# A change to a kernel

A Trainium2 kernel in raw Bass. Each change is traced through the code before it is run; then its result is given, and at the end why.

## The inputs

The reference program's inputs, by name, type and shape:

~~~text
dense_ctx: float32 [512, 16]
ids: int32 [512, 32]
tbl_0: float32 [1250, 32]
tbl_1: float32 [1250, 32]
tbl_2: float32 [1000, 32]
tbl_3: float32 [1000, 32]
tbl_4: float32 [1000, 32]
tbl_5: float32 [1000, 32]
tbl_6: float32 [12500, 32]
tbl_7: float32 [1250, 32]
tbl_8: float32 [125000, 32]
tbl_9: float32 [1000, 32]
tbl_10: float32 [1250, 32]
tbl_11: float32 [1250, 32]
tbl_12: float32 [125000, 32]
tbl_13: float32 [125000, 32]
tbl_14: float32 [1000, 32]
tbl_15: float32 [1250, 32]
tbl_16: float32 [1250, 32]
tbl_17: float32 [1250, 32]
tbl_18: float32 [1000, 32]
tbl_19: float32 [12500, 32]
tbl_20: float32 [12500, 32]
tbl_21: float32 [1000, 32]
tbl_22: float32 [1250, 32]
tbl_23: float32 [1000, 32]
tbl_24: float32 [12500, 32]
tbl_25: float32 [1250, 32]
tbl_26: float32 [1250, 32]
tbl_27: float32 [1000, 32]
tbl_28: float32 [1000, 32]
tbl_29: float32 [12500, 32]
tbl_30: float32 [125000, 32]
tbl_31: float32 [1000, 32]
W_top1: float32 [145, 512]
b_top1: float32 [512]
W_top2: float32 [512, 256]
b_top2: float32 [256]
W_top3: float32 [256, 1]
L0_rec_W0: float32 [128, 1024]
L0_rec_b0: float32 [128]
L0_rec_W1: float32 [128, 2048]
L0_rec_b1: float32 [128]
L0_rec_W2: float32 [1, 2048]
L0_rec_b2: float32 [1]
~~~

## The kernel

This version passes the check below.

~~~python
from contextlib import ExitStack
import concourse.bass as bass
from concourse import mybir
F32 = mybir.dt.float32
F32R = mybir.dt.float32r
I32 = mybir.dt.int32
ALU = mybir.AluOpType
ACT = mybir.ActivationFunctionType
AX = mybir.AxisListType
B, F, D = 512, 32, 32
H = 64
O = 2 * H
NDENSE = 16
U1, U2 = 512, 256
P = 128
NT = B // P
DC = 8
KC = D // DC
NCH = NT * KC
C = P * DC
HC = C // 2
Q4 = C // 4
G4 = P // F
NS = F // G4
SLO = NS // 2
RING = 2
SRING = 2
PAIRS0 = SLO // 2
PAIRS1 = NS // 2
PAIRS = PAIRS0 + PAIRS1
XQR = 4
def build(nc, tables, ids, dense_t, w0a, w0b, w0r, w1, w2, bias_cin, b2, wt1a, wt1b, bt1, wt2, bt2, wt3,
          ident_in, ones_in, mask_in, y_out):
    scratch = nc.dram_tensor("x_fields", (NCH, 2 * F, C), F32).ap()
    with ExitStack() as ctx:
        def sb(name, shape, dt=F32):
            return ctx.enter_context(nc.sbuf_tensor(name, shape, dt))
        def ps(name, shape):
            return ctx.enter_context(nc.psum_tensor(name, shape, F32))
        def sem(name):
            return ctx.enter_context(nc.semaphore(name))
        ids_sb = sb("ids_sb", [P, F], I32)
        gathered = sb("gathered", [P, F, D])
        emb = sb("emb", [P, 2, DC, G4, F])
        x4 = sb("x4", [P, 2, C])
        xs_lo = sb("xs_lo", [P, 2, SLO, C])
        xs_hi = sb("xs_hi", [P, SLO, C])
        x16 = sb("x16", [F, 2, C])
        xq = sb("xq", [P, XQR, Q4])
        hid = sb("hid", [P, 2, 2, C])
        prod = sb("prod", [P, RING, 2, C])
        raw = sb("raw", [P, 2, C])
        part_hi = sb("part_hi", [P, SRING, 2, C], F32R)
        part_lo = sb("part_lo", [P, SRING, 2, C], F32R)
        prod16 = sb("prod16", [2 * F, HC])
        direct = sb("direct", [P, 2, C])
        h1 = sb("h1", [P, C])
        qprod = sb("qprod", [P, Q4])
        z2 = sb("z2", [4, KC, Q4])
        dsum = sb("dsum", [P, KC, P])
        z2sum = sb("z2sum", [4, F])
        feat = sb("feat", [P, B])
        feat_small = sb("feat_small", [4 + NDENSE, B])
        emb_shift = hid[:].rearrange("p s v (d m) -> p (s v) d m", m=P)
        hid1 = x4[:].rearrange("p s (i b) -> p (s i) b", b=B)
        hid2 = hid[:, 0, 0, :].rearrange("p (i b) -> p i b", b=B)
        y_sb = sb("y_sb", [P, NT])
        w0_sb = sb("w0_sb", [P, SLO, O])
        w0b_sb = raw[:, 0, 0:SLO * O].rearrange("p (t o) -> p t o", o=O)
        w0r_sb = sb("w0r_sb", [2 * F, O])
        w1_sb = sb("w1_sb", [P, NS, O])
        w1_hi = sb("w1_hi", [P, NS, O], F32R)
        w1_lo = sb("w1_lo", [P, NS, O], F32R)
        w1b_sb = hid[:, 0, 0, :].rearrange("p (t o) -> p t o", o=O)
        w2_sb = sb("w2_sb", [P, F])
        bias_sb = sb("bias_sb", [P, 2])
        b2_sb = sb("b2_sb", [4, 1])
        wt1a_sb = sb("wt1a_sb", [P, U1])
        wt1b_sb = sb("wt1b_sb", [4 + NDENSE, U1])
        bt1_sb = sb("bt1_sb", [P, U1 // P])
        wt2_sb = sb("wt2_sb", [P, U1 // P, U2])
        bt2_sb = sb("bt2_sb", [P, U2 // P])
        wt3_sb = sb("wt3_sb", [P, U2 // P])
        ident = sb("ident", [P, P])
        ones = sb("ones", [P, 4])
        mask = sb("mask", [4, 4, F])
        z0_ps = ps("z0_ps", [P, 2, HC])
        z1_ps = ps("z1_ps", [P, 2, HC])
        t_ps = ps("t_ps", [P, DC // 2, P])
        q_ps = ps("q_ps", [P, 512])
        z0b_ps = ps("z0b_ps", [P, 2, HC])
        s_ps = z0b_ps[:, 0, :]
        s_w = sem("w_loaded")
        s_ids = sem("ids_loaded")
        s_gather = sem("rows_gathered")
        s_emb = sem("emb_ready")
        s_t = sem("transposed")
        s_x4 = sem("x4_ready")
        s_store = [sem(f"x_stored{i}") for i in range(2)]
        s_lo = [sem(f"lo_loaded{i}") for i in range(2)]
        s_hi = sem("hi_loaded")
        s_x16 = [sem(f"x16_loaded{i}") for i in range(2)]
        s_xq = [sem(f"xq_loaded{i}") for i in range(XQR)]
        s_lo_pair1 = sem("lo_pair1_loaded")
        s_shift = sem("emb_shifted")
        s_shift_t = sem("shift_transposed")
        s_fold = sem("w0_folded")
        s_prod = sem("prod_ready")
        s_used = sem("prod_used")
        s_raw = sem("raw_ready")
        s_part_hi = sem("part_hi_ready")
        s_part_lo = sem("part_lo_ready")
        s_parts_used = sem("parts_used")
        s_p16 = sem("prod16_ready")
        s_p16u = sem("prod16_used")
        s_hid = sem("hid_ready")
        s_z0e = sem("z0_copied")
        s_direct = sem("direct_ready")
        s_z1e = sem("z1_copied")
        s_q = sem("q_ready")
        s_qp = sem("qprod_ready")
        s_s = sem("s_ready")
        s_z2 = sem("z2_ready")
        s_dsum = sem("dsum_ready")
        s_z2s = sem("z2sum_ready")
        s_feat = sem("feat_ready")
        s_m1 = sem("tower1_ready")
        s_m1e = sem("tower1_copied")
        s_m2 = sem("tower2_ready")
        s_m2e = sem("tower2_copied")
        s_y = sem("y_ready")
        s_ye = sem("y_copied")
        s_out = sem("y_stored")
        s_table = sem("table_loaded")
        s_apart = sem("waits_apart")
        def pairs0(g, r, i):
            return i if isinstance(g, int) and KC * g + r == 0 else PAIRS * (KC * g + r - 1) + PAIRS0 + i
        def pairs1(g, r, i):
            last = isinstance(g, int) and KC * g + r == NCH - 1
            return PAIRS * (KC * g + r) + PAIRS0 + i + (0 if last else PAIRS0)
        def ring0(g, r, i):
            return (pairs0(0, r, i) if isinstance(g, int) and g == 0 else PAIRS * (r - 1) + PAIRS0 + i) % RING
        def ring1(g, r, i):
            return (pairs1(g, r, i) if isinstance(g, int) else pairs1(0, r, i)) % RING
        TB = [(0, B - P), (B - P, B)]
        def bank1(n, i):
            z0, z1 = ([z[:, j, :] for j in range(2)] for z in (z0_ps, z1_ps))
            more = [t_ps[:].rearrange("p d b -> p (d b)"), z0b_ps[:, 1, :]]
            return (more + z1 if n else z0 + more)[i]
        def bank2(n, i):
            return z0_ps[:, i, :]
        def z0_banks(g, r):
            return z0b_ps if isinstance(g, int) and g == 0 and r == 1 else z0_ps
        def reorder(eng, k):
            src = gathered[:, :, DC * k:DC * k + DC].rearrange("p f d -> p d f")
            eng.tensor_copy(emb[:, k % 2, :, :, :],
                            src.unsqueeze(2).broadcast_to([P, DC, G4, F])).then_inc(s_emb, 1)
        def t_bank(g, r, half):
            first = isinstance(g, int) and g == 0 and r < 2
            return q_ps[:].rearrange("p (d b) -> p d b", b=P) if first and half else t_ps[:]
        def wait_apart(eng, semaphore, value):
            eng.wait_ge(semaphore, value)
            eng.sem_inc(s_apart, 1)
        block = ctx.enter_context(nc.Block())
        def stages(eng, stage):
            stage(0, 0)
            stage(0, 1)
            with eng.Fori(0, NT - 1) as g:
                for r in range(2, 2 + KC):
                    stage(g, r)
            stage(NT - 1, 2)
            stage(NT - 1, 3)
        def after(g, r):
            last = isinstance(g, int) and g == NT - 1
            return not (isinstance(g, int) and g == 0 and r == 0), not (last and r == 3), not last
        @block.gpsimd
        def _(pool):
            def gather(g, first):
                pool.dma_start(ids_sb[:], ids[bass.ds(g, 1), :, :].rearrange("t p f -> (t p) f")).then_inc(s_ids, 16)
                wait_apart(pool, s_ids, 16 * (g + 1))
                if not first:
                    wait_apart(pool, s_emb, KC * g)
                for f in range(F):
                    pool.indirect_dma_start(
                        out=gathered[:, f, :], out_offset=None, in_=tables[f],
                        in_offset=bass.IndirectOffsetOnAxis(ap=ids_sb[:, f:f + 1], axis=0),
                    ).then_inc(s_gather, 16)
                wait_apart(pool, s_gather, 16 * F * (g + 1))
                if first:
                    wait_apart(pool, s_emb, 2)
                for k in range(2 if first else 0, KC):
                    wait_apart(pool, s_t, 2 * (KC * g + k - 1))
                    reorder(pool, k)
            gather(0, True)
            with pool.Fori(1, NT) as g:
                gather(g, False)
        @block.sync
        def _(sp):
            def shifted(c, at, tiles):
                row = scratch[bass.ds(c, 1), at:at + 1, 0:1]
                return bass.AP(row.tensor, row.offset, [[C, F], [G4 * C, tiles], [1, C]],
                               runtime_checks=row.runtime_checks)
            def store(g, k):
                c = KC * g + k
                wait_apart(sp, s_x4, 2 * (c + 1))
                sp.dma_start(stored(c), x4[0:2 * F, k % 2, :]).then_inc(s_store[k % 2], 16)
                wait_apart(sp, s_store[k % 2], 16 * ((KC // 2) * g + k // 2 + 1))
            def stored(c):
                return scratch[bass.ds(c, 1), :, :].rearrange("a m n -> (a m) n")
            def load_lo(c, p, lo, hi, loaded):
                for q in range(G4):
                    sp.dma_start(xs_lo[F * q:F * q + F, p, lo:hi, :],
                                 shifted(c, G4 * lo + q, hi - lo)).then_inc(loaded, 16)
            def load_x16(c, p):
                sp.dma_start(x16[:, p, :], stored(c)[F // 2:F // 2 + F, :]).then_inc(s_x16[p], 16)
            def spread(g, k):
                c = KC * g + k
                store(g, k)
                wait_apart(sp, s_prod, pairs1(g, k - 2, PAIRS1 // 2))
                load_lo(c, k % 2, 0, SLO, s_lo[k % 2])
                wait_apart(sp, s_p16, 2 * (c - 1))
                load_x16(c, k % 2)
                spread_q(g, k)
                spread_hi(g, k - 1)
            def spread_q(g, k):
                c = KC * g + k
                if not isinstance(g, int):
                    wait_apart(sp, s_qp, c - 3)
                for j in range(4):
                    sp.dma_start(xq[F * j:F * j + F, k, :], stored(c)[0:F, Q4 * j:Q4 * j + Q4]).then_inc(s_xq[k], 16)
            def spread_hi(g, r):
                c = KC * g + r
                if not isinstance(g, int) or c > 0:
                    wait_apart(sp, s_prod, pairs1(g, r - 1, PAIRS1))
                for q in range(G4):
                    sp.dma_start(xs_hi[F * q:F * q + F, :, :], shifted(c, G4 * SLO + q, SLO)).then_inc(s_hi, 16)
            store(0, 0)
            load_lo(0, 0, 2, SLO, s_lo_pair1)
            load_x16(0, 0)
            store(0, 1)
            load_lo(1, 1, 0, SLO, s_lo[1])
            load_x16(1, 1)
            load_lo(0, 0, 0, 2, s_lo[0])
            spread_hi(0, 0)
            spread_q(0, 0)
            spread_q(0, 1)
            for k in range(2, KC):
                spread(0, k)
            with sp.Fori(1, NT) as g:
                for k in range(KC):
                    spread(g, k)
            spread_hi(NT - 1, KC - 1)
            sp.wait_ge(s_ye, 1)
            sp.dma_start(y_out.rearrange("(p t) o -> p (t o)", t=NT), y_sb[:]).then_inc(s_out, 16)
            sp.wait_ge(s_out, 16)
        @block.scalar
        def _(act):
            loads = [(ident[:], ident_in), (w0_sb[:], w0a), (w0b_sb, w0b), (w0r_sb[:], w0r),
                     (bias_sb[:], bias_cin), (w1_sb[:], w1[:, 0, :, :]), (w1b_sb, w1[:, 1, :, :]), (w2_sb[H:P, :], w2), (b2_sb[:], b2),
                     (ones[:], ones_in), (mask[:], mask_in), (feat_small[4:4 + NDENSE, :], dense_t),
                     (wt1a_sb[:], wt1a), (wt1b_sb[:], wt1b), (bt1_sb[:], bt1), (wt2_sb[:], wt2),
                     (bt2_sb[:], bt2), (wt3_sb[:], wt3)]
            for dst, src in loads:
                act.dma_start(dst, src).then_inc(s_w, 16)
            def copy_x(g, r, half):
                c = KC * g + r
                act.wait_ge(s_t, 2 * c + half + 1)
                if half == 0 and not (isinstance(g, int) and g == 0 and r < 2):
                    act.wait_ge(s_p16, 2 * (c - 1))
                    act.wait_ge(s_store[r % 2], 16 * ((KC // 2) * g + r // 2))
                dst = x4[:, r % 2, :].rearrange("p (b d) -> p b d", d=DC)
                nc.scalar.activation(dst[:, :, half * DC // 2:(half + 1) * DC // 2],
                                     t_bank(g, r, half).rearrange("p d b -> p b d"), ACT.Copy).then_inc(s_x4, 1)
            def round_part(g, r, i):
                n = PAIRS1 * (KC * g + r) + i
                act.wait_ge(s_raw, n + 1)
                if not isinstance(n, int) or n >= SRING:
                    act.wait_ge(s_parts_used, n - SRING + 1)
                nc.scalar.activation(part_hi[:, i % SRING, :, :], raw[:], ACT.Copy).then_inc(s_part_hi, 1)
            def copy_z0(g, r, rounds):
                c = KC * g + r
                s = r % 2
                act.wait_ge(s_p16u, c + 1)
                if not (isinstance(g, int) and g == 0 and r < 2):
                    act.wait_ge(s_prod, pairs1(g, r - 2, PAIRS1))
                z = z0_banks(g, r)[:].rearrange("p h n -> p (h n)")
                def relu(out, lo, n):
                    return nc.scalar.activation(out, z[lo:lo + n, :], ACT.Relu, bias=bias_sb[lo:lo + n, 0:1])
                def variant_a():
                    relu(hid[0:H, s, 0, :], 0, H)
                    relu(hid[H:P, s, 0, :], 0, H).then_inc(s_hid, 1)
                def variant_b():
                    for q in range(G4):
                        last = relu(hid[F * q:F * q + F, s, 1, :], F * ((q + 1) % 2), F)
                    last.then_inc(s_hid, 1)
                if rounds:
                    variant_a()
                    round_part(g, r - 1, 1)
                    variant_b()
                else:
                    variant_b()
                    variant_a()
                if not (isinstance(g, int) and g == 0 and r < 2):
                    act.wait_ge(s_dsum, c - 1)
                relu(direct[H:P, s, :], H, H).then_inc(s_z0e, 1)
            def copy_z1(g, r):
                c = KC * g + r
                act.wait_ge(s_parts_used, PAIRS1 * (c + 1))
                z = z1_ps[:].rearrange("p h n -> p (h n)")
                nc.scalar.activation(direct[0:H, r % 2, :], z[0:H, :], ACT.Relu,
                                     bias=bias_sb[0:H, 1:2]).then_inc(s_direct, 1)
                if after(g, r)[0]:
                    act.wait_ge(s_q, c)
                nc.scalar.activation(h1[H:P, :], z[H:P, :], ACT.Relu, bias=bias_sb[H:P, 1:2]).then_inc(s_z1e, 1)
            def copy_z2(g, r):
                c = KC * g + r
                act.wait_ge(s_s, c + 1)
                if r % KC == 0 and not (isinstance(g, int) and g == 0 and r == 0):
                    act.wait_ge(s_z2s, g + r // KC)
                nc.scalar.activation(z2[:, r % KC, :], s_ps[0:4, 0:Q4], ACT.Relu,
                                     bias=b2_sb[:, 0:1]).then_inc(s_z2, 1)
            def copy_tower(n, bank, dst, width, bias, ready, copied):
                lo, hi = TB[n]
                for i in range(width // P):
                    act.wait_ge(ready, width // P * n + i + 1)
                    nc.scalar.activation(dst[:, i, lo:hi], bank(n, i)[:, lo:hi], ACT.Relu,
                                         bias=bias[:, i:i + 1]).then_inc(copied, 1)
            def stage(g, r):
                before, next1, next2 = after(g, r)
                if next1:
                    round_part(g, r, 0)
                if next2:
                    copy_x(g, r + 2, 0)
                if next1:
                    copy_z0(g, r + 1, True)
                else:
                    round_part(g, r, 1)
                    copy_tower(0, bank1, hid1, U1, bt1_sb, s_m1, s_m1e)
                if next2:
                    copy_x(g, r + 2, 1)
                for i in range(2, PAIRS1):
                    round_part(g, r, i)
                if before:
                    copy_z2(g, r - 1)
                if next1 and not next2:
                    round_part(g, r + 1, 0)
                copy_z1(g, r)
            act.wait_ge(s_w, 16 * len(loads))
            nc.scalar.activation(y_sb[:, 0:1], bias_sb[:, 0:1], ACT.Relu).then_inc(s_table, 1)
            for r in range(2):
                copy_x(0, r, 0)
                copy_x(0, r, 1)
            copy_z0(0, 0, False)
            stages(act, stage)
            copy_tower(0, bank2, hid2, U2, bt2_sb, s_m2, s_m2e)
            copy_z2(NT - 1, KC - 1)
            copy_tower(1, bank1, hid1, U1, bt1_sb, s_m1, s_m1e)
            copy_tower(1, bank2, hid2, U2, bt2_sb, s_m2, s_m2e)
            act.wait_ge(s_y, 1)
            nc.scalar.activation(y_sb[:], s_ps[:, 0:NT], ACT.Copy).then_inc(s_ye, 1)
        @block.vector
        def _(dve):
            dve.wait_ge(s_w, 16 * 18)
            for at in ((slice(F, 2 * F), slice(0, 1)), (slice(2 * F, P), slice(0, 1)), (slice(0, P), slice(1, SLO))):
                dve.tensor_tensor(w0_sb[at[0], at[1], :], w0_sb[at[0], at[1], :], w0b_sb[at[0], at[1], :],
                                  ALU.add).then_inc(s_fold, 1)
            dve.tensor_copy(w1_hi[:], w1b_sb).then_inc(s_fold, 1)
            dve.wait_ge(s_fold, 4)
            dve.tensor_tensor(w1_lo[:], w1b_sb, w1_hi[:], ALU.subtract).then_inc(s_fold, 1)
            dve.wait_ge(s_gather, 16 * F)
            reorder(dve, 0)
            dve.wait_ge(s_emb, 1)
            for t in range(2):
                row = emb[:, 0, :, t * G4 // F, t * G4:t * G4 + 1]
                fields = bass.AP(row.tensor, row.offset, [row.ap[0], [G4 * F, DC], [1, G4], [1, F]])
                dve.tensor_copy(emb_shift[:, t, :, :].rearrange("p d (q f) -> p d q f", f=F),
                                fields).then_inc(s_shift, 1)
            reorder(dve, 1)
            def pair(n, to, x0, x1):
                if not isinstance(n, int) or n >= RING:
                    dve.wait_ge(s_used, n - RING + 1)
                dve.tensor_tensor(prod[:, to, :, :], x0.unsqueeze(1).broadcast_to([P, 2, C]), x1,
                                  ALU.mult).then_inc(s_prod, 1)
            def layer0(g, r):
                c = KC * g + r
                s = r % 2
                dve.wait_ge(s_x4, 2 * (c + 1))
                if isinstance(g, int) and g == 0 and r == 0:
                    for t, tile in enumerate((z1_ps, z0b_ps)):
                        dve.wait_ge(s_shift_t, t + 1)
                        last = dve.tensor_tensor(
                            prod[:, 0, t, :].rearrange("p (b h d) -> p h d b", h=2, d=DC // 2),
                            x4[:, 0, :].rearrange("p (b h d) -> p h d b", h=2, d=DC // 2),
                            tile[:].rearrange("p h (d b) -> p h d b", b=P), ALU.mult)
                    last.then_inc(s_prod, 1)
                    dve.wait_ge(s_lo_pair1, 16 * G4)
                    pair(1, 1, x4[:, 0, :], xs_lo[:, 0, 2:4, :])
                else:
                    dve.wait_ge(s_lo[s], 16 * G4 * ((KC // 2) * g + r // 2 + 1))
                    for i in range(PAIRS0):
                        pair(pairs0(g, r, i), ring0(g, r, i), x4[:, s, :], xs_lo[:, s, 2 * i:2 * i + 2, :])
                dve.wait_ge(s_x16[s], 16 * ((KC // 2) * g + r // 2 + 1))
                if not (isinstance(g, int) and g == 0 and r == 0):
                    dve.wait_ge(s_p16u, c)
                for j in range(2):
                    last = dve.tensor_tensor(prod16[F * j:F * j + F, :], x4[0:F, s, HC * j:HC * j + HC],
                                             x16[:, s, HC * j:HC * j + HC], ALU.mult)
                    last.then_inc(s_p16, 1)
            def layer1(g, r, i, between=None):
                c = KC * g + r
                s = r % 2
                n = PAIRS1 * c + i
                if i == 0:
                    first = isinstance(g, int) and c == 0
                    dve.wait_ge(s_hid, 1 if first else 2 * c + 2)
                    if first:
                        dve.wait_ge(s_lo[0], 16 * G4)
                if i == PAIRS1 // 2:
                    dve.wait_ge(s_hi, 16 * G4 * (c + 1))
                t = 2 * i
                xs = xs_lo[:, s, t:t + 2, :] if t < SLO else xs_hi[:, t - SLO:t - SLO + 2, :]
                if not isinstance(n, int) or n > 0:
                    dve.wait_ge(s_part_lo, n)
                dve.tensor_tensor(raw[:], hid[:, s, 1, :].unsqueeze(1).broadcast_to([P, 2, C]), xs,
                                  ALU.mult).then_inc(s_raw, 1)
                if isinstance(g, int) and c == 0 and i == 0:
                    dve.wait_ge(s_hid, 2)
                pair(pairs1(g, r, i), ring1(g, r, i), hid[:, s, 0, :], xs)
                if between:
                    between(g, r - 1)
                dve.wait_ge(s_part_hi, n + 1)
                if not isinstance(n, int) or n >= SRING:
                    dve.wait_ge(s_parts_used, n - SRING + 1)
                dve.tensor_tensor(part_lo[:, i % SRING, :, :], raw[:], part_hi[:, i % SRING, :, :],
                                  ALU.subtract).then_inc(s_part_lo, 1)
            def sum_direct(g, r):
                c = KC * g + r
                dve.wait_ge(s_direct, c + 1)
                k = r % KC
                dve.tensor_reduce(dsum[:, k, :], direct[:, r % 2, :].rearrange("p (b d) -> p b d", d=DC),
                                  AX.X, ALU.add).then_inc(s_dsum, 1)
                if k == KC - 1:
                    dve.wait_ge(s_dsum, c + 1)
                    gb = g + r // KC
                    dve.tensor_reduce(feat[:, bass.ts(gb, P)], dsum[:].rearrange("p k b -> p b k"),
                                      AX.X, ALU.add).then_inc(s_feat, 1)
            def layer2(g, r):
                c = KC * g + r
                dve.wait_ge(s_q, c + 1)
                dve.wait_ge(s_xq[r % KC], 64 * (g + r // KC + 1))
                if not (isinstance(g, int) and g == 0 and r == 0):
                    dve.wait_ge(s_s, c)
                dve.tensor_tensor(qprod[:], q_ps[:, 0:Q4], xq[:, r % KC, :], ALU.mult).then_inc(s_qp, 1)
            def sum_z2(g, r):
                gb = g + r // KC
                dve.wait_ge(s_z2, KC * (gb + 1))
                dve.tensor_reduce(z2sum[:], z2[:].rearrange("p k (b d) -> p b k d", d=DC),
                                  AX.XY, ALU.add).then_inc(s_z2s, 1)
                dve.wait_ge(s_z2s, gb + 1)
                dve.tensor_tensor(feat_small[0:4, bass.ts(gb, P)].rearrange("p (j b) -> p j b", j=4),
                                  z2sum[:].unsqueeze(1).broadcast_to([4, 4, F]), mask[:],
                                  ALU.mult).then_inc(s_feat, 1)
            def stage(g, r):
                before, next1, _ = after(g, r)
                if next1:
                    layer0(g, r + 1)
                for i in range(PAIRS1):
                    layer1(g, r, i, {1: sum_direct, 2: layer2}.get(i) if before else None)
                    if i == 1 and (r - 2) % KC == KC - 1 and not (isinstance(g, int) and g == 0):
                        sum_z2(g, r - 2)
            layer0(0, 0)
            stages(dve, stage)
            sum_direct(NT - 1, KC - 1)
            layer2(NT - 1, KC - 1)
            sum_z2(NT - 1, KC - 1)
        @block.tensor
        def _(pe):
            def transposes(g, r, half):
                c = KC * g + r
                pe.wait_ge(s_emb, c + 1)
                two_banks = isinstance(g, int) and g == 0 and r < 2
                if not (two_banks and r == 0):
                    pe.wait_ge(s_x4, 2 * c + half - (1 if two_banks else 0))
                for i in range(DC // 2):
                    last = pe.transpose(t_bank(g, r, half)[:, i, :], emb[:, r % 2, half * DC // 2 + i, :, :].rearrange("p q f -> p (q f)"),
                                        ident[:])
                last.then_inc(s_t, 1)
            def matmuls(n, at, out, weights, start, stop):
                pe.wait_ge(s_prod, n + 1)
                for j in range(2):
                    for half in range(2):
                        last = pe.matmul(out[:, half, :], weights[j],
                                         prod[:, at, j, HC * half:HC * half + HC],
                                         start=start and j == 0, stop=stop and j == 1)
                last.then_inc(s_used, 1)
                return last
            def matmuls_parts(g, r, i):
                pe.wait_ge(s_part_lo, PAIRS1 * (KC * g + r) + i + 1)
                for j in range(2):
                    for w, p in ((w1_hi, part_hi), (w1_hi, part_lo), (w1_lo, part_hi)):
                        for half in range(2):
                            last = pe.matmul(z1_ps[:, half, :], w[:, 2 * i + j, :],
                                             p[:, i % SRING, j, HC * half:HC * half + HC], start=False,
                                             stop=i == PAIRS1 - 1 and j == 1 and w is w1_lo)
                last.then_inc(s_parts_used, 1)
            def layer0(g, r):
                c = KC * g + r
                if not (isinstance(g, int) and g == 0 and r < 2):
                    pe.wait_ge(s_z0e, c)
                for i in range(PAIRS0):
                    matmuls(pairs0(g, r, i), ring0(g, r, i), z0_banks(g, r), [w0_sb[:, 2 * i + j, :] for j in range(2)], i == 0, False)
                pe.wait_ge(s_p16, 2 * (c + 1))
                for half in range(2):
                    rows = slice(F * half, F * half + F)
                    last = pe.matmul(z0_banks(g, r)[:, half, :], w0r_sb[rows, :], prod16[rows, :],
                                     start=False, stop=True)
                last.then_inc(s_p16u, 1)
            def layer2_q(g, r):
                c = KC * g + r
                pe.wait_ge(s_z1e, c + 1)
                if not (isinstance(g, int) and g == 0 and r == 0):
                    wait_apart(pe, s_qp, c)
                for j in range(4):
                    last = pe.matmul(q_ps[F * j:F * j + F, 0:Q4], w2_sb[H:P, :], h1[H:P, Q4 * j:Q4 * j + Q4],
                                     start=True, stop=True)
                last.then_inc(s_q, 1)
            def layer2_sum(g, r):
                c = KC * g + r
                pe.wait_ge(s_qp, c + 1)
                if not (isinstance(g, int) and g == 0 and r == 0):
                    pe.wait_ge(s_z2, c)
                pe.matmul(s_ps[0:4, 0:Q4], ones[:], qprod[:], start=True, stop=True).then_inc(s_s, 1)
            def tower1(n, i):
                lo, hi = TB[n]
                pe.matmul(bank1(n, i)[:, lo:hi], wt1a_sb[:, P * i:P * i + P], feat[:, lo:hi],
                          start=True, stop=False)
                pe.wait_ge(s_feat, 2 * hi // P)
                pe.matmul(bank1(n, i)[:, lo:hi], wt1b_sb[:, P * i:P * i + P], feat_small[:, lo:hi],
                          start=False, stop=True).then_inc(s_m1, 1)
            def stage(g, r):
                before, next1, next2 = after(g, r)
                if next2:
                    transposes(g, r + 2, 0)
                if next1:
                    layer0(g, r + 1)
                if next2:
                    transposes(g, r + 2, 1)
                c = KC * g + r
                if before:
                    pe.wait_ge(s_z1e, c)
                if not next1:
                    pe.wait_ge(s_z0e, NCH)
                    pe.wait_ge(s_feat, 2 * (NT - 1))
                for i in range(PAIRS1):
                    if not next1 and i < 2:
                        tower1(0, 2 * i)
                        tower1(0, 2 * i + 1)
                    matmuls(pairs1(g, r, i), ring1(g, r, i), z1_ps, [w1_sb[:, 2 * i + j, :] for j in range(2)],
                            i == 0, False)
                    if i == 1 and before:
                        layer2_q(g, r - 1)
                    if i == 3 and before:
                        layer2_sum(g, r - 1)
                    matmuls_parts(g, r, i)
            pe.wait_ge(s_w, 16 * 18)
            pe.wait_ge(s_fold, 5)
            transposes(0, 0, 0)
            transposes(0, 0, 1)
            for t, tile in enumerate((z1_ps, z0b_ps)):
                pe.wait_ge(s_shift, t + 1)
                for d in range(DC):
                    half, i = divmod(d, DC // 2)
                    last = pe.transpose(tile[:, half, P * i:P * i + P], emb_shift[:, t, d, :], ident[:])
                last.then_inc(s_shift_t, 1)
            transposes(0, 1, 0)
            transposes(0, 1, 1)
            layer0(0, 0)
            stages(pe, stage)
            def tower2(n, i):
                lo, hi = TB[n]
                for k in range(U1 // P):
                    if i == 0:
                        pe.wait_ge(s_m1e, U1 // P * n + k + 1)
                    last = pe.matmul(bank2(n, i)[:, lo:hi], wt2_sb[:, k, P * i:P * i + P], hid1[:, k, lo:hi],
                                     start=(k == 0), stop=(k == U1 // P - 1))
                last.then_inc(s_m2, 1)
            def tower3(n):
                lo, hi = TB[n]
                pe.wait_ge(s_m2e, U2 // P * (n + 1))
                for t in range(lo // P, hi // P):
                    for k in range(U2 // P):
                        last = pe.matmul(s_ps[:, t:t + 1], hid2[:, k, P * t:P * t + P], wt3_sb[:, k:k + 1],
                                         start=(k == 0), stop=(k == U2 // P - 1))
                return last
            tower2(0, 0)
            layer2_q(NT - 1, KC - 1)
            tower2(0, 1)
            layer2_sum(NT - 1, KC - 1)
            pe.wait_ge(s_z2, NCH)
            tower3(0)
            pe.wait_ge(s_feat, 2 * NT - 1)
            for i in range(U1 // P):
                tower1(1, i)
            for i in range(U2 // P):
                tower2(1, i)
            tower3(1).then_inc(s_y, 1)
def kernel(**inputs):
    import numpy as np
    import concourse.bacc as bacc
    from concourse.bass_utils import run_bass_kernel_spmd
    a = {k: np.asarray(v) for k, v in inputs.items()}
    l = np.arange(F)
    q = np.arange(G4)[:, None]
    w0 = a["L0_rec_W0"].reshape(O, F, F)
    m = (l + q + G4 * np.arange(NS)[:, None, None]) % F
    mo = m[:SLO].transpose(1, 2, 0)
    ll = np.broadcast_to(l[None, :, None], mo.shape)
    w0a = w0[:, ll, mo].transpose(1, 2, 3, 0).reshape(P, SLO, O)
    w0b = w0[:, mo, ll].transpose(1, 2, 3, 0).reshape(P, SLO, O)
    w0r = w0[:, l, (l + F // 2) % F].T
    w1 = a["L0_rec_W1"].reshape(O, H, F)
    order = np.r_[H:O, 0:H]
    mm = np.broadcast_to(m.transpose(1, 2, 0)[..., None], (G4, F, NS, 2))
    hh = F * ((q[:, :, None, None] + np.arange(2)) % 2) + l[None, :, None, None]
    w1t = w1[order][:, np.broadcast_to(hh, mm.shape), mm].transpose(1, 2, 4, 3, 0).reshape(P, 2, NS, O)
    wt1 = a["W_top1"]
    arrays = {
        "ids": a["ids"].reshape(P, NT, F).transpose(1, 0, 2),
        "dense_t": a["dense_ctx"].reshape(P, NT, NDENSE).transpose(2, 1, 0).reshape(NDENSE, B),
        "w0a": w0a, "w0b": w0b, "w0r": np.concatenate([w0r, w0r]), "w1": w1t,
        "w2": a["L0_rec_W2"].reshape(H, F),
        "bias_cin": np.stack([a["L0_rec_b0"], a["L0_rec_b1"][order]], axis=1),
        "b2": np.repeat(a["L0_rec_b2"].reshape(1, 1), 4, axis=0),
        "wt1a": wt1[order], "wt1b": np.concatenate([np.repeat(wt1[O:O + 1], 4, axis=0), wt1[O + 1:]]),
        "bt1": a["b_top1"].reshape(U1 // P, P).T,
        "wt2": a["W_top2"].reshape(U1 // P, P, U2).transpose(1, 0, 2),
        "bt2": a["b_top2"].reshape(U2 // P, P).T, "wt3": a["W_top3"].reshape(U2 // P, P).T,
        "ident": np.eye(P, dtype=np.float32),
        "ones": np.repeat(np.eye(4, dtype=np.float32), F, axis=0),
        "mask": np.repeat(np.eye(4, dtype=np.float32), F, axis=1).reshape(4, 4, F),
    }
    arrays = {k: np.ascontiguousarray(v) for k, v in arrays.items()}
    tables = {f"tbl_{f}": a[f"tbl_{f}"] for f in range(F)}
    nc = bacc.Bacc("TRN2", target_bir_lowering=False, num_devices=1)
    def dram(name, x):
        return nc.dram_tensor(f"in_{name}", x.shape, mybir.dt.from_np(x.dtype), kind="ExternalInput").ap()
    tabs = [dram(k, v) for k, v in tables.items()]
    args = [dram(k, v) for k, v in arrays.items()]
    y = nc.dram_tensor("out_y", (B, 1), F32, kind="ExternalOutput").ap()
    build(nc, tabs, *args, y)
    feeds = {f"in_{k}": v for k, v in {**tables, **arrays}.items()}
    r = run_bass_kernel_spmd(nc, [feeds], core_ids=[0])
    return r.results[0]["out_y"]
~~~

## The check

Each version is built for the chip and then run in the instruction-level simulator with its race detector on. The run must end, and the outputs must be finite and agree with the reference within bounds. A version can fail by a data race, a semaphore race, a deadlock, NaN or inf, wrong values, a read of memory that it has not written, or a refusal by the build. The simulator fills memory that was never written with NaN and refuses most reads of bytes that still belong to an earlier tile. The race detector takes semaphore waits and drains, with what follows from them, as order. Queue order serves between TensorE's matmuls and transposes, except in the row-tile case below; on another engine it does not order a compute instruction's write after an earlier compute instruction's read, whatever the distance. It also counts as data races, when nothing orders them, two engines on one PSUM bank and 32-partition quadrant, reads included; two matmuls from different row tiles of one tiling mode into one bank and quadrant; and two Pool instructions in which different Q7 cores both read or both write the same 16 partitions, the cores being counted from each operand's start partition. A wait on an engine's compute instruction covers its earlier compute instructions. Most reads of SBUF or PSUM bytes last written under another tensor's name are refused, padding included.

## Change 1, to the kernel above

~~~diff
--- before.py
+++ after.py
@@ -29,8 +29,8 @@
 PAIRS1 = NS // 2
 PAIRS = PAIRS0 + PAIRS1
 XQR = 4
-def build(nc, tables, ids, dense_t, w0a, w0b, w0r, w1, w2, bias_cin, b2, wt1a, wt1b, bt1, wt2, bt2, wt3,
-          ident_in, ones_in, mask_in, y_out):
+def build(nc, tables, ids, dense_t, w0a, w0b, w16, w1, w2, bias_cin, b2, wt1a, wt1b, bt1, wt2, bt2, wt3,
+          ident_in, ones_in, mask_in, signs_in, y_out):
     scratch = nc.dram_tensor("x_fields", (NCH, 2 * F, C), F32).ap()
     with ExitStack() as ctx:
         def sb(name, shape, dt=F32):
@@ -45,14 +45,16 @@
         x4 = sb("x4", [P, 2, C])
         xs_lo = sb("xs_lo", [P, 2, SLO, C])
         xs_hi = sb("xs_hi", [P, SLO, C])
-        x16 = sb("x16", [F, 2, C])
         xq = sb("xq", [P, XQR, Q4])
+        xq16 = sb("xq16", [P, 2, Q4])
         hid = sb("hid", [P, 2, 2, C])
         prod = sb("prod", [P, RING, 2, C])
         raw = sb("raw", [P, 2, C])
         part_hi = sb("part_hi", [P, SRING, 2, C], F32R)
         part_lo = sb("part_lo", [P, SRING, 2, C], F32R)
-        prod16 = sb("prod16", [2 * F, HC])
+        prod16 = sb("prod16", [P, Q4])
+        round16 = sb("round16", [P, Q4], F32R)
+        parts16 = sb("parts16", [P, Q4], F32R)
         direct = sb("direct", [P, 2, C])
         h1 = sb("h1", [P, C])
         qprod = sb("qprod", [P, Q4])
@@ -67,7 +69,12 @@
         y_sb = sb("y_sb", [P, NT])
         w0_sb = sb("w0_sb", [P, SLO, O])
         w0b_sb = raw[:, 0, 0:SLO * O].rearrange("p (t o) -> p t o", o=O)
-        w0r_sb = sb("w0r_sb", [2 * F, O])
+        w16_sb = sb("w16_sb", [P, 2, O])
+        w16_round = sb("w16_round", [P, O], F32R)
+        w16_rest = sb("w16_rest", [P, O])
+        w16_hi = sb("w16_hi", [P, G4, O], F32R)
+        w16_lo = sb("w16_lo", [P, G4, O], F32R)
+        signs = sb("signs", [P, 1 + 2 * G4])
         w1_sb = sb("w1_sb", [P, NS, O])
         w1_hi = sb("w1_hi", [P, NS, O], F32R)
         w1_lo = sb("w1_lo", [P, NS, O], F32R)
@@ -99,9 +106,9 @@
         s_store = [sem(f"x_stored{i}") for i in range(2)]
         s_lo = [sem(f"lo_loaded{i}") for i in range(2)]
         s_hi = sem("hi_loaded")
-        s_x16 = [sem(f"x16_loaded{i}") for i in range(2)]
+        s_xq16 = [sem(f"xq16_loaded{i}") for i in range(2)]
         s_xq = [sem(f"xq_loaded{i}") for i in range(XQR)]
-        s_lo_pair1 = sem("lo_pair1_loaded")
+        s_lo_pair0 = sem("lo_pair0_loaded")
         s_shift = sem("emb_shifted")
         s_shift_t = sem("shift_transposed")
         s_fold = sem("w0_folded")
@@ -112,7 +119,9 @@
         s_part_lo = sem("part_lo_ready")
         s_parts_used = sem("parts_used")
         s_p16 = sem("prod16_ready")
-        s_p16u = sem("prod16_used")
+        s_round16 = sem("round16_ready")
+        s_parts16 = sem("parts16_ready")
+        s_p16u = sem("parts16_used")
         s_hid = sem("hid_ready")
         s_z0e = sem("z0_copied")
         s_direct = sem("direct_ready")
@@ -188,6 +197,7 @@
                 wait_apart(pool, s_gather, 16 * F * (g + 1))
                 if first:
                     wait_apart(pool, s_emb, 2)
+                    wait_apart(pool, s_shift, SLO)
                 for k in range(2 if first else 0, KC):
                     wait_apart(pool, s_t, 2 * (KC * g + k - 1))
                     reorder(pool, k)
@@ -211,23 +221,21 @@
                 for q in range(G4):
                     sp.dma_start(xs_lo[F * q:F * q + F, p, lo:hi, :],
                                  shifted(c, G4 * lo + q, hi - lo)).then_inc(loaded, 16)
-            def load_x16(c, p):
-                sp.dma_start(x16[:, p, :], stored(c)[F // 2:F // 2 + F, :]).then_inc(s_x16[p], 16)
+            def load_xq(c, k, shift, to, loaded):
+                for j in range(4):
+                    sp.dma_start(to[F * j:F * j + F, k, :],
+                                 stored(c)[shift:shift + F, Q4 * j:Q4 * j + Q4]).then_inc(loaded[k], 16)
             def spread(g, k):
                 c = KC * g + k
                 store(g, k)
                 wait_apart(sp, s_prod, pairs1(g, k - 2, PAIRS1 // 2))
                 load_lo(c, k % 2, 0, SLO, s_lo[k % 2])
-                wait_apart(sp, s_p16, 2 * (c - 1))
-                load_x16(c, k % 2)
-                spread_q(g, k)
-                spread_hi(g, k - 1)
-            def spread_q(g, k):
-                c = KC * g + k
+                wait_apart(sp, s_p16, c - 1)
+                load_xq(c, k % 2, F // 2, xq16, s_xq16)
                 if not isinstance(g, int):
                     wait_apart(sp, s_qp, c - 3)
-                for j in range(4):
-                    sp.dma_start(xq[F * j:F * j + F, k, :], stored(c)[0:F, Q4 * j:Q4 * j + Q4]).then_inc(s_xq[k], 16)
+                load_xq(c, k, 0, xq, s_xq)
+                spread_hi(g, k - 1)
             def spread_hi(g, r):
                 c = KC * g + r
                 if not isinstance(g, int) or c > 0:
@@ -235,15 +243,15 @@
                 for q in range(G4):
                     sp.dma_start(xs_hi[F * q:F * q + F, :, :], shifted(c, G4 * SLO + q, SLO)).then_inc(s_hi, 16)
             store(0, 0)
-            load_lo(0, 0, 2, SLO, s_lo_pair1)
-            load_x16(0, 0)
+            load_xq(0, 0, F // 2, xq16, s_xq16)
+            load_xq(0, 0, 0, xq, s_xq)
             store(0, 1)
-            load_lo(1, 1, 0, SLO, s_lo[1])
-            load_x16(1, 1)
-            load_lo(0, 0, 0, 2, s_lo[0])
+            load_lo(1, 1, 0, 2, s_lo_pair0)
+            load_lo(1, 1, 2, SLO, s_lo[1])
+            load_xq(1, 1, F // 2, xq16, s_xq16)
+            load_xq(1, 1, 0, xq, s_xq)
+            load_lo(0, 0, 0, SLO, s_lo[0])
             spread_hi(0, 0)
-            spread_q(0, 0)
-            spread_q(0, 1)
             for k in range(2, KC):
                 spread(0, k)
             with sp.Fori(1, NT) as g:
@@ -255,7 +263,7 @@
             sp.wait_ge(s_out, 16)
         @block.scalar
         def _(act):
-            loads = [(ident[:], ident_in), (w0_sb[:], w0a), (w0b_sb, w0b), (w0r_sb[:], w0r),
+            loads = [(ident[:], ident_in), (w0_sb[:], w0a), (w0b_sb, w0b), (w16_sb[:], w16), (signs[:], signs_in),
                      (bias_sb[:], bias_cin), (w1_sb[:], w1[:, 0, :, :]), (w1b_sb, w1[:, 1, :, :]), (w2_sb[H:P, :], w2), (b2_sb[:], b2),
                      (ones[:], ones_in), (mask[:], mask_in), (feat_small[4:4 + NDENSE, :], dense_t),
                      (wt1a_sb[:], wt1a), (wt1b_sb[:], wt1b), (bt1_sb[:], bt1), (wt2_sb[:], wt2),
@@ -266,11 +274,14 @@
                 c = KC * g + r
                 act.wait_ge(s_t, 2 * c + half + 1)
                 if half == 0 and not (isinstance(g, int) and g == 0 and r < 2):
-                    act.wait_ge(s_p16, 2 * (c - 1))
+                    act.wait_ge(s_p16, c - 1)
                     act.wait_ge(s_store[r % 2], 16 * ((KC // 2) * g + r // 2))
                 dst = x4[:, r % 2, :].rearrange("p (b d) -> p b d", d=DC)
                 nc.scalar.activation(dst[:, :, half * DC // 2:(half + 1) * DC // 2],
                                      t_bank(g, r, half).rearrange("p d b -> p b d"), ACT.Copy).then_inc(s_x4, 1)
+            def round_16(g, r):
+                act.wait_ge(s_p16, KC * g + r + 1)
+                nc.scalar.activation(round16[:], prod16[:], ACT.Copy).then_inc(s_round16, 1)
             def round_part(g, r, i):
                 n = PAIRS1 * (KC * g + r) + i
                 act.wait_ge(s_raw, n + 1)
@@ -328,6 +339,7 @@
             def stage(g, r):
                 before, next1, next2 = after(g, r)
                 if next1:
+                    round_16(g, r + 1)
                     round_part(g, r, 0)
                 if next2:
                     copy_x(g, r + 2, 0)
@@ -350,6 +362,7 @@
             for r in range(2):
                 copy_x(0, r, 0)
                 copy_x(0, r, 1)
+            round_16(0, 0)
             copy_z0(0, 0, False)
             stages(act, stage)
             copy_tower(0, bank2, hid2, U2, bt2_sb, s_m2, s_m2e)
@@ -360,22 +373,36 @@
             nc.scalar.activation(y_sb[:], s_ps[:, 0:NT], ACT.Copy).then_inc(s_ye, 1)
         @block.vector
         def _(dve):
-            dve.wait_ge(s_w, 16 * 18)
+            dve.wait_ge(s_w, 16 * 19)
             for at in ((slice(F, 2 * F), slice(0, 1)), (slice(2 * F, P), slice(0, 1)), (slice(0, P), slice(1, SLO))):
                 dve.tensor_tensor(w0_sb[at[0], at[1], :], w0_sb[at[0], at[1], :], w0b_sb[at[0], at[1], :],
                                   ALU.add).then_inc(s_fold, 1)
             dve.tensor_copy(w1_hi[:], w1b_sb).then_inc(s_fold, 1)
-            dve.wait_ge(s_fold, 4)
+            dve.tensor_tensor(w16_sb[:, 0, :], w16_sb[:, 0, :], w16_sb[:, 1, :], ALU.add).then_inc(s_fold, 1)
+            dve.wait_ge(s_fold, 5)
             dve.tensor_tensor(w1_lo[:], w1b_sb, w1_hi[:], ALU.subtract).then_inc(s_fold, 1)
-            dve.wait_ge(s_gather, 16 * F)
-            reorder(dve, 0)
-            dve.wait_ge(s_emb, 1)
-            for t in range(2):
+            dve.tensor_copy(w16_round[:], w16_sb[:, 0, :]).then_inc(s_fold, 1)
+            dve.wait_ge(s_fold, 7)
+            dve.tensor_tensor(w16_rest[:], w16_sb[:, 0, :], w16_round[:], ALU.subtract).then_inc(s_fold, 1)
+            def signed(to, w, at):
+                dve.tensor_tensor(to[:], w[:].unsqueeze(1).broadcast_to([P, G4, O]),
+                                  signs[:, at:at + G4].unsqueeze(2).broadcast_to([P, G4, O]),
+                                  ALU.mult).then_inc(s_fold, 1)
+            signed(w16_hi, w16_round, 1)
+            dve.wait_ge(s_fold, 9)
+            signed(w16_lo, w16_rest, 1 + G4)
+            def shift_emb(t):
                 row = emb[:, 0, :, t * G4 // F, t * G4:t * G4 + 1]
                 fields = bass.AP(row.tensor, row.offset, [row.ap[0], [G4 * F, DC], [1, G4], [1, F]])
                 dve.tensor_copy(emb_shift[:, t, :, :].rearrange("p d (q f) -> p d q f", f=F),
                                 fields).then_inc(s_shift, 1)
+            reorder(dve, 0)
+            dve.wait_ge(s_emb, 1)
+            shift_emb(0)
+            shift_emb(1)
             reorder(dve, 1)
+            shift_emb(2)
+            shift_emb(3)
             def pair(n, to, x0, x1):
                 if not isinstance(n, int) or n >= RING:
                     dve.wait_ge(s_used, n - RING + 1)
@@ -385,27 +412,34 @@
                 c = KC * g + r
                 s = r % 2
                 dve.wait_ge(s_x4, 2 * (c + 1))
-                if isinstance(g, int) and g == 0 and r == 0:
-                    for t, tile in enumerate((z1_ps, z0b_ps)):
-                        dve.wait_ge(s_shift_t, t + 1)
-                        last = dve.tensor_tensor(
-                            prod[:, 0, t, :].rearrange("p (b h d) -> p h d b", h=2, d=DC // 2),
-                            x4[:, 0, :].rearrange("p (b h d) -> p h d b", h=2, d=DC // 2),
-                            tile[:].rearrange("p h (d b) -> p h d b", b=P), ALU.mult)
-                    last.then_inc(s_prod, 1)
-                    dve.wait_ge(s_lo_pair1, 16 * G4)
-                    pair(1, 1, x4[:, 0, :], xs_lo[:, 0, 2:4, :])
-                else:
-                    dve.wait_ge(s_lo[s], 16 * G4 * ((KC // 2) * g + r // 2 + 1))
-                    for i in range(PAIRS0):
+                first = isinstance(g, int) and g == 0
+                for i in range(PAIRS0):
+                    if first and r == 0:
+                        for j, tile in enumerate((z1_ps, z0b_ps)):
+                            dve.wait_ge(s_shift_t, 2 * i + j + 1)
+                            last = dve.tensor_tensor(
+                                prod[:, i, j, :].rearrange("p (b h d) -> p h d b", h=2, d=DC // 2),
+                                x4[:, 0, :].rearrange("p (b h d) -> p h d b", h=2, d=DC // 2),
+                                tile[:].rearrange("p h (d b) -> p h d b", b=P), ALU.mult)
+                        last.then_inc(s_prod, 1)
+                    else:
+                        if first and r == 1 and i == 0:
+                            dve.wait_ge(s_lo_pair0, 16 * G4)
+                        else:
+                            dve.wait_ge(s_lo[s], 16 * G4 * ((KC // 2) * g + r // 2 + 1))
                         pair(pairs0(g, r, i), ring0(g, r, i), x4[:, s, :], xs_lo[:, s, 2 * i:2 * i + 2, :])
-                dve.wait_ge(s_x16[s], 16 * ((KC // 2) * g + r // 2 + 1))
+                dve.wait_ge(s_xq16[s], 64 * ((KC // 2) * g + r // 2 + 1))
+                dve.wait_ge(s_xq[r % KC], 64 * (g + r // KC + 1))
+                if not (first and r == 0):
+                    dve.wait_ge(s_parts16, c)
+                dve.tensor_tensor(prod16[:], xq[:, r % KC, :], xq16[:, s, :], ALU.mult).then_inc(s_p16, 1)
+            def parts_16(g, r):
+                c = KC * g + r
+                dve.wait_ge(s_round16, c + 1)
                 if not (isinstance(g, int) and g == 0 and r == 0):
                     dve.wait_ge(s_p16u, c)
-                for j in range(2):
-                    last = dve.tensor_tensor(prod16[F * j:F * j + F, :], x4[0:F, s, HC * j:HC * j + HC],
-                                             x16[:, s, HC * j:HC * j + HC], ALU.mult)
-                    last.then_inc(s_p16, 1)
+                dve.scalar_tensor_tensor(parts16[:], prod16[:], signs[:, 0:1], round16[:],
+                                         ALU.mult, ALU.subtract).then_inc(s_parts16, 1)
             def layer1(g, r, i, between=None):
                 c = KC * g + r
                 s = r % 2
@@ -425,6 +459,8 @@
                                   ALU.mult).then_inc(s_raw, 1)
                 if isinstance(g, int) and c == 0 and i == 0:
                     dve.wait_ge(s_hid, 2)
+                if i == 0 and after(g, r)[1]:
+                    parts_16(g, r + 1)
                 pair(pairs1(g, r, i), ring1(g, r, i), hid[:, s, 0, :], xs)
                 if between:
                     between(g, r - 1)
@@ -469,6 +505,7 @@
                     if i == 1 and (r - 2) % KC == KC - 1 and not (isinstance(g, int) and g == 0):
                         sum_z2(g, r - 2)
             layer0(0, 0)
+            parts_16(0, 0)
             stages(dve, stage)
             sum_direct(NT - 1, KC - 1)
             layer2(NT - 1, KC - 1)
@@ -509,11 +546,11 @@
                     pe.wait_ge(s_z0e, c)
                 for i in range(PAIRS0):
                     matmuls(pairs0(g, r, i), ring0(g, r, i), z0_banks(g, r), [w0_sb[:, 2 * i + j, :] for j in range(2)], i == 0, False)
-                pe.wait_ge(s_p16, 2 * (c + 1))
-                for half in range(2):
-                    rows = slice(F * half, F * half + F)
-                    last = pe.matmul(z0_banks(g, r)[:, half, :], w0r_sb[rows, :], prod16[rows, :],
-                                     start=False, stop=True)
+                pe.wait_ge(s_parts16, c + 1)
+                for w in (w16_hi, w16_lo):
+                    for j in range(4):
+                        last = pe.matmul(z0_banks(g, r)[:, j // 2, Q4 * (j % 2):Q4 * (j % 2) + Q4], w[:, j, :],
+                                         parts16[:], start=False, stop=w is w16_lo)
                 last.then_inc(s_p16u, 1)
             def layer2_q(g, r):
                 c = KC * g + r
@@ -562,18 +599,24 @@
                     if i == 3 and before:
                         layer2_sum(g, r - 1)
                     matmuls_parts(g, r, i)
-            pe.wait_ge(s_w, 16 * 18)
-            pe.wait_ge(s_fold, 5)
+            pe.wait_ge(s_w, 16 * 19)
+            pe.wait_ge(s_fold, 10)
             transposes(0, 0, 0)
             transposes(0, 0, 1)
-            for t, tile in enumerate((z1_ps, z0b_ps)):
-                pe.wait_ge(s_shift, t + 1)
-                for d in range(DC):
-                    half, i = divmod(d, DC // 2)
-                    last = pe.transpose(tile[:, half, P * i:P * i + P], emb_shift[:, t, d, :], ident[:])
-                last.then_inc(s_shift_t, 1)
+            def shift_tiles(i):
+                for j, tile in enumerate((z1_ps, z0b_ps)):
+                    pe.wait_ge(s_shift, 2 * i + j + 1)
+                    if i and j == 0:
+                        pe.wait_ge(s_prod, i)
+                    for d in range(DC):
+                        half, at = divmod(d, DC // 2)
+                        last = pe.transpose(tile[:, half, P * at:P * at + P],
+                                            emb_shift[:, 2 * i + j, d, :], ident[:])
+                    last.then_inc(s_shift_t, 1)
+            shift_tiles(0)
             transposes(0, 1, 0)
             transposes(0, 1, 1)
+            shift_tiles(1)
             layer0(0, 0)
             stages(pe, stage)
             def tower2(n, i):
@@ -617,7 +660,7 @@
     ll = np.broadcast_to(l[None, :, None], mo.shape)
     w0a = w0[:, ll, mo].transpose(1, 2, 3, 0).reshape(P, SLO, O)
     w0b = w0[:, mo, ll].transpose(1, 2, 3, 0).reshape(P, SLO, O)
-    w0r = w0[:, l, (l + F // 2) % F].T
+    w16 = np.stack([w0[:, l, (l + F // 2) % F].T, w0[:, (l + F // 2) % F, l].T], axis=1)
     w1 = a["L0_rec_W1"].reshape(O, H, F)
     order = np.r_[H:O, 0:H]
     mm = np.broadcast_to(m.transpose(1, 2, 0)[..., None], (G4, F, NS, 2))
@@ -627,7 +670,7 @@
     arrays = {
         "ids": a["ids"].reshape(P, NT, F).transpose(1, 0, 2),
         "dense_t": a["dense_ctx"].reshape(P, NT, NDENSE).transpose(2, 1, 0).reshape(NDENSE, B),
-        "w0a": w0a, "w0b": w0b, "w0r": np.concatenate([w0r, w0r]), "w1": w1t,
+        "w0a": w0a, "w0b": w0b, "w16": np.tile(w16, (G4, 1, 1)), "w1": w1t,
         "w2": a["L0_rec_W2"].reshape(H, F),
         "bias_cin": np.stack([a["L0_rec_b0"], a["L0_rec_b1"][order]], axis=1),
         "b2": np.repeat(a["L0_rec_b2"].reshape(1, 1), 4, axis=0),
@@ -638,6 +681,10 @@
         "ident": np.eye(P, dtype=np.float32),
         "ones": np.repeat(np.eye(4, dtype=np.float32), F, axis=0),
         "mask": np.repeat(np.eye(4, dtype=np.float32), F, axis=1).reshape(4, 4, F),
+        "signs": np.concatenate([np.tile(np.repeat(np.array([[0], [1]], np.float32), F // 2, axis=0), (G4, 1))] +
+                                [np.kron(np.eye(G4, dtype=np.float32),
+                                         np.repeat(np.array([[-1], [x]], np.float32), F // 2, axis=0))
+                                 for x in (1, 0)], axis=1),
     }
     arrays = {k: np.ascontiguousarray(v) for k, v in arrays.items()}
     tables = {f"tbl_{f}": a[f"tbl_{f}"] for f in range(F)}
~~~

### Trace

1. Hunks in order.
- `build` takes `w16` and `signs_in`, dropping `w0r`.
- Buffers: `x16` goes; `xq16`, `round16`, `parts16`, `w16_*`, `signs` come; `prod16` becomes [P, Q4].
- Semaphores: `s_xq16`, `s_lo_pair0`, `s_round16`, `s_parts16` are new; `s_p16` now counts one per chunk.
- Pool waits for `s_shift` at `SLO` before its first reorders.
- SP: `load_xq` feeds `xq` and `xq16`, and the prologue order changes.
- ACT: 19 loads, `round_16`, new `s_p16` counts.
- DVE start: extra folds, `signed`, `shift_emb`; the block with `dve.wait_ge(s_gather, 16 * F)`, `reorder(dve, 0)` and the two-shift loop is replaced.
- DVE `layer0` builds both first pairs from PSUM; `parts_16` is added.
- PE: eight field-16 matmuls, `shift_tiles(0)` and `shift_tiles(1)`.
- Host: `w16` and `signs` arrays.

2. Space. The removed tiles are `x16` (8192 bytes per partition), the old `prod16` (2048) and `w0r_sb` (512), 10752 in all. The new ones are `xq16` 2048, `prod16`, `round16` and `parts16` 3072, `w16_sb` 1024, `w16_round` and `w16_rest` 1024, `w16_hi` and `w16_lo` 4096, `signs` 36, so 11300 in all. Growth is about half a KiB. The large tiles sum to roughly 201 KiB against about 208 KiB usable. No shortage follows.

3. Load counts. The list had 18 entries and one became two, so 19; DVE and PE both wait for `16 * 19`, and ACT uses `len(loads)`. The counts agree.

4. Fold counts. Three `w0_sb` adds, `w1_hi` and the `w16_sb` add reach 5; `w1_lo` makes 6, `w16_round` 7. `w16_rest` waits for 7 and makes 8. `signed(w16_hi, ...)` reads `w16_round`, covered by 7, and makes 9. `signed(w16_lo, ...)` waits for 9, which covers `w16_rest`, and makes 10. PE waits for 10. These close.

5. The replaced DVE block. The old text was `dve.wait_ge(s_gather, 16 * F)`, then `reorder(dve, 0)`, then `dve.wait_ge(s_emb, 1)`. The new text goes from `signed(w16_lo, w16_rest, 1 + G4)` and the definition of `shift_emb` straight to `reorder(dve, 0)`. Is the gather wait moved elsewhere on this queue? The added lines of the hunk hold no `s_gather`; the only remaining waits on it are `wait_apart(pool, s_gather, ...)` in Pool's `gather`.
`reorder` reads `gathered[:, :, DC * k:DC * k + DC]`, all 32 fields. Those bytes are written by 32 `pool.indirect_dma_start` calls, each incrementing `s_gather` by 16, so 512 marks them landed.

6. Does another wait order the gather before that read? Before `reorder(dve, 0)` DVE waits only for `s_w` (ACT's loads) and `s_fold` (DVE's own work). ACT's loads wait for nothing from Pool. Pool's `s_gather` wait releases only Pool, and the next thing DVE could learn from Pool is `s_emb` beyond 2, which Pool raises only after waiting for `s_emb` 2 and `s_shift` 4 from DVE. DVE's `wait_ge(s_emb, 1)` is met by its own first reorder. So no path leads from the row DMAs to the read.
The Trainium skill's DMA page says that the full semaphore increment is what shows that data has landed. Here the consumer does not look at it. `reorder(dve, 1)` has the same gap. A data race follows whatever the timing.

7. What would the read see? Pool first loads the ids, then issues 32 software-generated DMAs; DVE waits for 19 hardware-queue loads and does ten short ops. If the DVE gets there first, `gathered` still holds NaN fill, so NaN may also go into `emb`. That depends on timing; the missing order does not.

8. Shift buffers. `emb_shift` has four slots over `hid`, indexes 0 to 3. Slot 0 overlays `w1b_sb`, whose last read is `w1_lo` (fold 6); the wait for fold 9 covers it before `shift_emb(0)`. Fields start at 4t, at most 12, and run to 12+3+31=46 in the repeated `emb` row of 128, within bounds. `shift_emb(2)` and `(3)` read `emb[:, 0]`, and Pool overwrites that slot only after `s_shift` 4. This closes.

9. PSUM reuse in `shift_tiles(1)`. PE rewrites `z1_ps` and `z0b_ps` after `pe.wait_ge(s_prod, i)` with i=1. DVE raises `s_prod` to 1 after reading both tiles, and its next reads wait for `s_shift_t` 3 and 4. `z0_ps` and `t_ps` are other banks. No bank conflict here.

10. Field-16 chain. At c=0 DVE raises `s_p16` to 1 after `xq16` and `xq` reach 64, ACT rounds to make `s_round16` 1, DVE `parts_16` makes `s_parts16` 1, PE makes `s_p16u` 1. At c=1 DVE waits for `s_parts16` 1 before overwriting `prod16`, which covers ACT's read as well, since `parts_16` waited for `s_round16`. ACT's next `round16` write waits for `s_p16` 2, issued after that. For a middle chunk, `parts_16` for c+1 sits before `pair` in `layer1(c, 0)`, so PE's `layer0(c+1)` is released before the pair needs its ring slot. No cycle appears.

11. Slots. `xq16` slot reload waits for `s_p16` c-1, that is chunk c-2 read. `xq` for g≥1 waits for `s_qp` c-3, the last layer-2 read of chunk c-4, later than the `prod16` read. `copy_x` waits for `s_p16` c-1, which covers the DVE reads of the x4 slot at c-2. These close.

12. Arithmetic. Low rows of each 32-block give -round and high rows product minus round. `w16_hi` has signs -1 and +1, `w16_lo` has -1 and 0, which yields round·w_hi + rest·w_hi + round·w_rest over the folded weight. `scalar_tensor_tensor` takes a [P, 1] scalar and SBUF inputs all starting at partition 0. Values agree.

13. Weighing. The waits of the rebuilt field-16 path hold together. The removed `s_gather` wait leaves `reorder(dve, 0)` unordered against all 32 gathers on every schedule; NaN from the same read is only a timing consequence. The forecast is a failure by data race on `gathered`.

Verdict before the run: it fails with a data race (chance of passing: 3 in 100).

### Result

The version read memory that it had not written, or went out of bounds.

~~~text
RuntimeError: Attempt to read data for sbuf tensor gathered (id: 7) accessed memory that's partially uninitialized
~~~

## Why change 1 failed

Another version passed the same check. Against the failing version:

~~~diff
--- before.py
+++ after.py
@@ -396,6 +396,7 @@
                 fields = bass.AP(row.tensor, row.offset, [row.ap[0], [G4 * F, DC], [1, G4], [1, F]])
                 dve.tensor_copy(emb_shift[:, t, :, :].rearrange("p d (q f) -> p d q f", f=F),
                                 fields).then_inc(s_shift, 1)
+            dve.wait_ge(s_gather, 16 * F)
             reorder(dve, 0)
             dve.wait_ge(s_emb, 1)
             shift_emb(0)
@@ -550,7 +551,7 @@
                 for w in (w16_hi, w16_lo):
                     for j in range(4):
                         last = pe.matmul(z0_banks(g, r)[:, j // 2, Q4 * (j % 2):Q4 * (j % 2) + Q4], w[:, j, :],
-                                         parts16[:], start=False, stop=w is w16_lo)
+                                         parts16[:], start=False, stop=w is w16_lo and j % 2 == 1)
                 last.then_inc(s_p16u, 1)
             def layer2_q(g, r):
                 c = KC * g + r
~~~

Change 1 rewrote the start of the Vector block and dropped `dve.wait_ge(s_gather, 16 * F)` from before `reorder(dve, 0)`. That copy reads `gathered[:, :, DC * k:DC * k + DC]` for all 32 fields. The bytes come from 32 `pool.indirect_dma_start` calls, each adding 16 to `s_gather`, so only 512 marks them all landed.

The waits left ahead of the copy are on `s_w` and on `s_fold`, up to 9. The first counts ACT's weight loads and the second the Vector engine's own work. Neither follows the gathers. The Vector engine therefore reached a read of `gathered` while only part of it had been written; the message names that tensor as "partially uninitialized". The reader is likely `reorder(dve, 0)`, the first read of it on any engine, though the message does not name the instruction.

The rule comes from the message and the check: most reads of memory never written are refused, this copy's among them. The added line `dve.wait_ge(s_gather, 16 * F)` cures it by holding the copy until every row has landed; the same line protected the passing kernel. A chip would be harmed too: the Trainium skill's page on DMA says that only the full count means all data landed, so early reads can take stale rows into `emb`.

The trace in hindsight. Steps 5 and 6 found the lost wait and its consequence for order. Step 7 went wrong: it said the fill "may also go into `emb`" and left the outcome to timing. Step 13 then ranked "data race on `gathered`" first.

One rule was not applied: the check refuses most reads of unwritten memory, this copy's among them, so the NaN fill would not be read into `emb`. The likely timing stood in step 7 itself but was not weighed: Pool must load `ids_sb`, wait, and issue 32 indirect DMAs, whereas the Vector block waits for 19 loads and does ten short operations. No earlier write fills `gathered`, so a copy that is early meets bytes never written. That pointed to a refused read before a race report; the exact moment of arrival could not be settled without a run.

Step 10 also says the `s_parts16` wait covers ACT's read of `prod16`; that holds, since `parts_16` waits for `s_round16`. The passing version also narrows `stop=w is w16_lo` to the second matmul of each bank. The trace did not examine that flag and the message says nothing of it, so the run does not settle whether it was a second fault; it does not touch `gathered`.

To carry over. When a block is rewritten, list each wait it held and find a surviving wait that covers the same DMA. If the unordered read is the first of a buffer nothing else has written, weigh a refused read of unwritten bytes ahead of a race report.
